# A change to a kernel

A Trainium2 kernel in Tile. Each change is traced through the code before it is run; then its result is given, and at the end why.

## The inputs

The reference program's inputs, by name, type and shape:

~~~text
x: float32 [16, 384, 16, 16]
L0_conv_qk_w: float32 [768, 384]
L0_conv_alpha: float32 [1, 12, 1, 1]
L0_conv_beta: float32 [1, 12, 1, 1]
L0_conv_gamma: float32 [1, 12, 1, 1]
L1_conv_dw_w: float32 [384, 1, 7, 7]
L1_conv_dw_b: float32 [384]
L1_conv_ln_g: float32 [384]
L1_conv_ln_b: float32 [384]
L1_conv_w1: float32 [384, 1536]
L1_conv_b1: float32 [1536]
L1_conv_grn_g: float32 [1536]
L1_conv_grn_b: float32 [1536]
L1_conv_w2: float32 [1536, 384]
L1_conv_b2: float32 [384]
L2_conv_fusion_w: float32 [384, 768]
L2_conv_fusion_b: float32 [384]
L2_conv_ln_w: float32 [384]
L2_conv_ln_b: float32 [384]
L3_conv_bn1_w: float32 [384]
L3_conv_bn1_b: float32 [384]
L3_conv_bn1_m: float32 [384]
L3_conv_bn1_v: float32 [384]
L3_conv_cw1: float32 [384, 384]
L3_conv_cb1: float32 [384]
L3_conv_dw: float32 [384, 1, 3, 3]
L3_conv_db: float32 [384]
L3_conv_bn2_w: float32 [384]
L3_conv_bn2_b: float32 [384]
L3_conv_bn2_m: float32 [384]
L3_conv_bn2_v: float32 [384]
L3_conv_cw2: float32 [384, 384]
L3_conv_cb2: float32 [384]
L3_conv_qkv_w: float32 [1152, 384]
L3_conv_proj_w: float32 [384, 384]
L3_conv_proj_b: float32 [384]
L3_conv_ln_w: float32 [384]
L3_conv_ln_b: float32 [384]
L3_conv_mlp_w1: float32 [384, 1536]
L3_conv_mlp_b1: float32 [1536]
L3_conv_mlp_w2: float32 [1536, 384]
L3_conv_mlp_b2: float32 [384]
~~~

## The kernel

This version passes the check below. Parts that the changes do not touch are left out, as marked.

~~~python
from contextlib import ExitStack
import concourse.bass as bass
import concourse.tile as tile
from concourse import mybir
from concourse.bass import ts
from concourse.masks import make_identity
from concourse._compat import with_exitstack
F32 = mybir.dt.float32
AF = mybir.ActivationFunctionType
ALU = mybir.AluOpType
AX = mybir.AxisListType
PSUM = bass.MemoryType.PSUM
P = 128
C = 384
NC = C // P
NB = 2
NF = 8
HW = 16
S = HW * HW
N = NF * S
HD = 32
NPAIR = C // (2 * HD)
FF = 4 * C
NFC = FF // P
BLK = 512
NBLK = N // BLK
NIP = NBLK
NQC = N // P
ADDS = ((4, 4, 4, 4), (4, 4, 4, 4))
XB, YB, SB = 12, 2, 22
TB = BLK // P
RB = 2 * HW
HD3 = 48
MOST = 1e18
NJ = 4
PJ = 2 * HD3
NZ = PJ + 2
_VECS = [
    ("alpha", 1), ("beta", 1), ("gamma", 1),
    ("L1_dw_w", 49), ("L1_dw_b", 1), ("L1_ln_g", 1), ("L1_ln_b", 1), ("L1_b2", 1),
    ("L2_fusion_b", 1), ("L2_ln_w", 1), ("L2_ln_b", 1),
    ("L3_bn1_w", 1), ("L3_bn1_b", 1), ("L3_bn1_m", 1), ("L3_bn1_v", 1), ("L3_cb1", 1),
    ("L3_dw", 9), ("L3_db", 1),
    ("L3_bn2_w", 1), ("L3_bn2_b", 1), ("L3_bn2_m", 1), ("L3_bn2_v", 1), ("L3_cb2", 1),
    ("L3_proj_b", 1), ("L3_ln_w", 1), ("L3_ln_b", 1), ("L3_mlp_b2", 1),
]
_WIDE = ["L1_b1", "L1_grn_g", "L1_grn_b", "L3_mlp_b1"]
_COL, _NCOL = {}, 0
for _name, _n in _VECS:
    _COL[_name] = (_NCOL, _n)
    _NCOL += NC * _n
for _name in _WIDE:
    _COL[_name] = (_NCOL, 1)
    _NCOL += NFC
class InOrder:
    def __init__(self, tc, engine):
        self.tc, self.engine, self.last = tc, engine, None
    def __getattr__(self, name):
        make = getattr(self.engine, name)
        def pinned(*args, **kw):
            self.last = self.tc.keep_in_program_order(make(*args, **kw))
            return self.last
        return pinned
class Op:
    def __init__(self, engine, length, after=(), takes=(), gives=(), makes=None, lag=0.15, table=None):
        self.engine, self.length, self.after, self.lag = engine, length, after, lag
        self.takes, self.gives, self.makes, self.table = takes, gives, makes, table
        self.ready = None
class Plan:
    def __init__(self, room):
        self.room = {tag: [0.0] * n for tag, n in room.items()}
        self.free_at = {e: 0.0 for e in ("PE", "ACT", "DVE", "SP")}
        self.made, self.table = {}, None
    def start(self, op):
        at = self.free_at.get(op.engine, 0.0)
        for a in op.after:
            a = a if isinstance(a, Op) else self.made.get(a)
            if a is None or a.ready is None:
                return None
            at = max(at, a.ready)
        for tag, n in op.takes:
            free = self.room[tag]
            if len(free) < n:
                return None
            at = max(at, free[n - 1])
        if op.table and op.table != self.table:
            at += 1.3
        return at
    def run(self, op):
        at = self.start(op)
        assert at is not None
        for tag, n in op.takes:
            del self.room[tag][:n]
        if op.engine:
            self.free_at[op.engine] = at + op.length
        op.ready = at + op.length + op.lag
        for tag, n in op.gives:
            self.room[tag] = sorted(self.room[tag] + [op.ready] * n)
        if op.makes:
            self.made[op.makes] = op
        self.table = op.table or self.table
    def level(self):
        at = max(self.free_at.values())
        self.free_at = {e: at for e in self.free_at}
    def step(self, task):
        if task.head is None or self.start(task.head) is None:
            return False
        self.run(task.head)
        task.advance()
        return True
    def all(self, tasks, slack):
        while True:
            starts = []
            for t in tasks:
                at = None if t.head is None else self.start(t.head)
                if at is not None:
                    starts.append((at, t.rank, t))
            if not starts:
                assert all(t.head is None for t in tasks), [t.name for t in tasks if t.head]
                return
            first = min(starts, key=lambda s: s[:2])[0] + slack
            self.step(min((s for s in starts if s[0] <= first), key=lambda s: (s[1], s[0]))[2])
class Task:
    def __init__(self, name, rank, ops):
        self.name, self.rank, self.ops = name, rank, ops
        self.head = next(ops, None)
    def advance(self):
        self.head = next(self.ops, None)
def channel_means(nc, pool, X, cols, b):
    parts = pool.tile([P, NC, NBLK], F32, tag="parts", name=f"parts_{b}")
    for n in range(NBLK):
        nc.vector.tensor_reduce(parts[:, :, n], X[b][n], AX.X, ALU.add)
    gm = pool.tile([P, NC], F32, tag="gm", name=f"gm_{b}")
    nc.vector.tensor_reduce(gm, parts, AX.X, ALU.add)
    nc.vector.scalar_tensor_tensor(gm, gm, -1.0 / N, cols("gamma"), ALU.mult, ALU.mult)
    return gm
def attention_general(tc, X, L0, block, col, cols, ident, first_loads):
    nc = tc.nc
    with ExitStack() as actx:
        wqp = actx.enter_context(tc.tile_pool(name="wqp", bufs=1))
        wqk_sb = wqp.tile([P, NC, 2, C], F32, name="wqk_sb")
        first_loads(wqk_sb)
        vp = actx.enter_context(tc.tile_pool(name="vp", bufs=NQC))
        qkp = actx.enter_context(tc.tile_pool(name="qkp", bufs=2))
        ep = actx.enter_context(tc.tile_pool(name="ep", bufs=2))
        np_ = actx.enter_context(tc.tile_pool(name="np", bufs=4))
        sp = actx.enter_context(tc.tile_pool(name="sp", bufs=2))
        ps1 = actx.enter_context(tc.tile_pool(name="ps1", bufs=2, space=PSUM))
        ps2 = actx.enter_context(tc.tile_pool(name="ps2", bufs=2, space=PSUM))
        psa = actx.enter_context(tc.tile_pool(name="psa", bufs=2, space=PSUM))
        def bank(name):
            return ps1.tile([P, BLK], F32, tag="bank", name=name)
        for b in range(NB):
            V = []
            for t in range(NQC):
                pt = bank(f"vt_{b}_{t}")
                for c in range(NC):
                    nc.tensor.transpose(
                        pt[:, ts(c, P)], X[b][t // TB][:, c, ts(t % TB, P)], ident
                    )
                v = vp.tile([P, NPAIR, 3, HD], F32, tag="v", name=f"v_{b}_{t}")
                nc.gpsimd.memset(v[:, :, 1, :], 1.0)
                nc.vector.tensor_copy(
                    v[:, :, ::2, :],
                    pt[:, :C].rearrange("p (r j d) -> p r j d", j=2, d=HD),
                )
                V.append(v)
            gm = channel_means(nc, sp, X, cols, b)
            L0[b] = [block(f"l0_{b}_{n}") for n in range(NBLK)]
            va, dn = {}, {}
            for pr in range(NPAIR):
                g, half = pr // 2, pr % 2
                q = qkp.tile([P, N], F32, tag="q", name=f"q_{b}_{pr}")
                k = qkp.tile([P, N], F32, tag="k", name=f"k_{b}_{pr}")
                for n in range(NBLK):
                    pp = bank(f"qk_{b}_{pr}_{n}")
                    for w in range(2):
                        for c in range(NC):
                            nc.tensor.matmul(
                                pp[ts(w, 2 * HD), :],
                                wqk_sb[:, c, w, ts(pr, 2 * HD)],
                                X[b][n][:, c, :],
                                start=(c == 0),
                                stop=(c == NC - 1),
                            )
                    for j in range(2):
                        nc.scalar.activation(
                            q[64 * j : 64 * j + HD, ts(n, BLK)],
                            pp[HD * j : HD * (j + 1), :],
                            AF.Copy,
                            scale=HD**-0.5,
                        )
                        nc.vector.tensor_copy(
                            k[64 * j : 64 * j + HD, ts(n, BLK)],
                            pp[64 + HD * j : 64 + HD * (j + 1), :],
                        )
                for j in range(2):
                    nc.gpsimd.memset(k[64 * j + HD : 64 * j + HD + 1, :], 1.0)
                mx = sp.tile([P, 2 * NQC, NBLK], F32, tag="mx", name=f"mx_{b}_{pr}")
                for t in range(NQC):
                    for n in range(NBLK):
                        for j in range(2):
                            sc = bank(f"sc_{b}_{pr}_{t}_{n}_{j}")
                            rows = slice(64 * j, 64 * j + HD)
                            nc.tensor.matmul(
                                sc, q[rows, ts(t, P)], k[rows, ts(n, BLK)], start=True, stop=True
                            )
                            nc.vector.tensor_reduce(
                                mx[:, j * NQC + t, n : n + 1], sc, AX.X, ALU.max
                            )
                nm = sp.tile([P, 2 * NQC], F32, tag="nm", name=f"nm_{b}_{pr}")
                nc.vector.tensor_reduce(nm, mx, AX.X, ALU.max, negate=True)
                nmp = bank(f"nmp_{b}_{pr}")
                nc.tensor.transpose(nmp[: 2 * NQC, :P], nm, ident)
                nmT = sp.tile([2 * NQC, P], F32, tag="nmT", name=f"nmT_{b}_{pr}")
                nc.vector.tensor_copy(nmT, nmp[: 2 * NQC, :P])
                for j in range(2):
                    nc.sync.dma_start(
                        q[64 * j + HD : 64 * j + HD + 1, :].rearrange(
                            "o (t p) -> o t p", p=P
                        ),
                        nmT[ts(j, NQC), :],
                    )
                for n in range(NBLK):
                    av = psa.tile([P, BLK], F32, tag="av", name=f"av_{b}_{pr}_{n}")
                    for t in range(NQC):
                        st = ps2.tile([P, 2, BLK], F32, tag="st", name=f"st_{b}_{pr}_{n}_{t}")
                        for j in range(2):
                            rows = slice(64 * j, 64 * j + HD + 1)
                            nc.tensor.matmul(
                                st[:, j, :],
                                k[rows, ts(t, P)],
                                q[rows, ts(n, BLK)],
                                start=True,
                                stop=True,
                            )
                        e = ep.tile([P, 2, BLK], F32, tag="e", name=f"e_{b}_{pr}_{n}_{t}")
                        nc.scalar.activation(e, st, AF.Exp)
                        for j in range(2):
                            nc.tensor.matmul(
                                av[ts(j, 64), :],
                                V[t][:, pr, j : j + 2, :].rearrange("p o d -> p (o d)"),
                                e[:, j, :],
                                start=(t == 0),
                                stop=(t == NQC - 1),
                            )
                    if half == 0:
                        va[n] = np_.tile([P, BLK], F32, tag="va", name=f"va_{b}_{g}_{n}")
                        dn[n] = np_.tile([P, BLK], F32, tag="dn", name=f"dn_{b}_{g}_{n}")
                    for j in range(2):
                        at = slice(64 * half + HD * j, 64 * half + HD * (j + 1))
                        nc.scalar.copy(va[n][at, :], av[96 * j : 96 * j + HD, :])
                        nc.scalar.copy(dn[n][at, :], av[HD * (j + 1) : HD * (j + 2), :])
                    if half == 1:
                        xg = np_.tile([P, BLK], F32, tag="xg", name=f"xg_{b}_{g}_{n}", bufs=1)
                        nc.scalar.activation(
                            xg,
                            X[b][n][:, g, :],
                            AF.Identity,
                            scale=col("alpha", g),
                            bias=gm[:, g : g + 1],
                        )
                        nc.vector.reciprocal(dn[n], dn[n])
                        nc.vector.tensor_tensor(va[n], va[n], dn[n], ALU.mult)
                        nc.vector.scalar_tensor_tensor(
                            L0[b][n][:, g, :], va[n], col("beta", g), xg, ALU.mult, ALU.add
                        )
def attention(tc, X, L0, block, small, col, cols, ident, ones, load_qk, banks, fill, bound):
    nc = tc.nc
    pe, act, dve = (InOrder(tc, e) for e in (nc.tensor, nc.scalar, nc.vector))
    units = [(b, g) for b in range(NB) for g in range(NC)]
    with ExitStack() as actx:
        pool = lambda name, bufs, **kw: actx.enter_context(tc.tile_pool(name=name, bufs=bufs, **kw))
        wqk_sb = pool("wqp", 1).tile([P, NC, 2, C], F32, name="wqk_sb")
        load_qk(wqk_sb)
        ep = pool("ep", 8)
        sp = pool("sp", 4)
        op = pool("op", 2)
        pst = pool("pst", 3, space=PSUM)
        pacc = pool("pacc", 1, space=PSUM)
        def bank2(name):
            return pst.tile([P, 2, BLK], F32, tag="st", name=name)
        banks.append(lambda name: bank2(name)[:, 0, :])
        fill(-1)
        def projections(b, g):
            made = {w: [None] * NBLK for w in "qkv"}
            u = b * NC + g
            def qk(j, n):
                w = "qk"[j]
                pp = bank2(f"p{w}_{u}_{n}")
                for c in range(NC):
                    pe.matmul(
                        pp[:, 0, :],
                        wqk_sb[:, c, j, ts(g, P)],
                        X[b][n][:, c, :],
                        start=(c == 0),
                        stop=(c == NC - 1),
                    )
                o = made[w][n] = small(f"{w}_{u}_{n}")
                (act.copy if j == 0 else dve.tensor_copy)(o, pp[:, 0, :])
            def values(n):
                pp = bank2(f"pv_{u}_{n}")
                for t in range(TB):
                    pe.transpose(pp[:, 0, ts(t, P)], X[b][n][:, g, ts(t, P)], ident)
                o = made["v"][n] = small(f"v_{u}_{n}")
                act.copy(o, pp[:, 0, :])
            step = lambda f, *a: lambda: f(*a)
            early = [step(qk, 1, 0), step(qk, 0, 0), step(values, 0)]
            for n in range(1, NBLK):
                early += [step(qk, 1, n), step(values, n)]
            late = [step(qk, 0, n) for n in range(1, NBLK)]
            return made, early, late
        due = {}
        def unit(u, made, gm):
            b, g = units[u]
            q, keys, v = made["q"], made["k"], made["v"]
            adds = ADDS[b]
            acc, sums, rs = {}, {}, {}
            def scores(n, t):
                es = []
                for i in range(2):
                    es.append(ep.tile([P, 2, BLK], F32, tag="e", name=f"e_{u}_{n}_{t}_{i}"))
                sts = [bank2(f"st_{u}_{n}_{t}_{i}") for i in range(2)]
                for h in range(4):
                    rows = slice(HD * h, HD * (h + 1))
                    pe.matmul(
                        sts[h // 2][:, h % 2, :],
                        keys[t // TB][rows, ts(t % TB, P)],
                        q[n][rows, :],
                        start=True,
                        stop=True,
                    )
                for i in range(2):
                    act.activation(es[i], sts[i], AF.Exp, scale=HD**-0.5)
                return es
            def weighted(n, t, es):
                if t == 0:
                    acc["av"] = pacc.tile([P, BLK], F32, tag="av", name=f"av_{u}_{n}")
                for h in range(4):
                    pe.matmul(
                        acc["av"][HD * h : HD * (h + 1), :],
                        v[t // TB][:, (t % TB) * P + HD * h : (t % TB) * P + HD * (h + 1)],
                        es[h // 2][:, h % 2, :],
                        start=(t == 0),
                        stop=(t == NQC - 1),
                    )
                at = t % adds[n]
                for i in range(2):
                    if at == 0:
                        sums[i] = es[i]
                    elif at == 1:
                        s = sp.tile([P, 2, BLK], F32, tag="s", name=f"s_{u}_{n}_{t}_{i}")
                        dve.tensor_tensor(s, sums[i], es[i], ALU.add)
                        sums[i] = s
                    else:
                        dve.tensor_tensor(sums[i], sums[i], es[i], ALU.add)
                k = (u * NBLK + n) * NQC + t
                if at == adds[n] - 1:
                    parts = 1 if t == NQC - 1 else adds[n]
                    for i in range(parts):
                        due.setdefault(k + 2 + i, []).append(
                            lambda i=i, summed=dict(sums): weights(
                                n, t, summed, ts(i, BLK // parts)
                            )
                        )
                for f in due.pop(k, ()):
                    f()
                if t == NQC - 1:
                    va = op.tile([P, BLK], F32, tag="va", name=f"va_{u}_{n}")
                    act.activation(va, acc["av"], AF.Copy, scale=1.0)
                    xg = op.tile([P, BLK], F32, tag="xg", name=f"xg_{u}_{n}")
                    act.activation(
                        xg, X[b][n][:, g, :], AF.Identity, scale=col("alpha", g), bias=gm
                    )
                    due[k + 2].append(lambda: finish(n, va, xg))
                    due.setdefault(k + 5, []).append(lambda: reciprocals(n))
            def weights(n, t, summed, at):
                if t == adds[n] - 1 and at.start == 0:
                    acc["dn"] = pacc.tile([P, BLK], F32, tag="dn", name=f"dn_{u}_{n}")
                for h in range(4):
                    pe.matmul(
                        acc["dn"][HD * h : HD * (h + 1), at],
                        ones[:, :HD],
                        summed[h // 2][:, h % 2, at],
                        start=(t == adds[n] - 1 and at.start == 0),
                        stop=(t == NQC - 1),
                    )
            def finish(n, va, xg):
                if g == 0:
                    L0[b][n] = block(f"l0_{b}_{n}")
                k = u * NBLK + n
                r = op.tile([P, BLK], F32, tag="r", name=f"r_{u}_{n}")
                act.activation(r, acc["dn"], AF.Identity, accum_out=bound[:, 0, k : k + 1])
                dve.reciprocal(r, r)
                rs[n] = r
                dve.tensor_tensor(va, va, r, ALU.mult)
                dve.scalar_tensor_tensor(
                    L0[b][n][:, g, :], va, col("beta", g), xg, ALU.mult, ALU.add
                )
            def reciprocals(n):
                k = u * NBLK + n
                junk = op.tile([P, BLK], F32, tag="junk", name=f"junk_{u}_{n}", bufs=1)
                act.activation(junk, rs.pop(n), AF.Identity, accum_out=bound[:, 1, k : k + 1])
            return scores, weighted
        gms = {0: channel_means(nc, op, X, cols, 0)}
        made, early, late_steps = projections(*units[0])
        for s in early:
            s()
        before = None
        for u, (b, g) in enumerate(units):
            steps = late_steps
            if b not in gms:
                gms[b] = channel_means(nc, op, X, cols, b)
            scores, weighted = unit(u, made, gms[b][:, g : g + 1])
            if u + 1 < len(units):
                made, early, late_steps = projections(*units[u + 1])
                steps = steps + early
            for n in range(NBLK):
                for t in range(NQC):
                    es = scores(n, t)
                    if before:
                        before()
                    before = lambda f=weighted, a=(n, t, es): f(*a)
                    if t % 4 == 0 and steps:
                        steps.pop(0)()
                    fill((u * NBLK + n) * NQC + t)
            assert not steps
        before()
        for k in sorted(due):
            for f in due[k]:
                f()
        banks.pop()
@with_exitstack
def conv_seq_kernel(
    ctx: ExitStack,
    tc: tile.TileContext,
    x: bass.AP,
    wqk: bass.AP,
    vecs: bass.AP,
    w1: bass.AP,
    w2: bass.AP,
    fusion_wT: bass.AP,
    cw1T: bass.AP,
    cw2T: bass.AP,
    qkv_wT: bass.AP,
    proj_wT: bass.AP,
    mlp_w1: bass.AP,
    mlp_w2: bass.AP,
    masks: bass.AP,
    out: bass.AP,
    unsafe,
):
    nc = tc.nc
    fast = unsafe is not None
    const = ctx.enter_context(tc.tile_pool(name="const", bufs=1))
    blocks = ctx.enter_context(tc.tile_pool(name="blocks", bufs=XB))
    def block(name, tag="x"):
        return blocks.tile([P, NC, BLK], F32, tag=tag, name=name, bufs=XB if tag == "x" else YB)
    X = {b: [block(f"x_{b}_{n}") for n in range(NBLK)] for b in range(NB)}
    vec = const.tile([P, _NCOL], F32, name="vec")
    mk = const.tile([P, NZ + PJ], F32, name="mk")
    def load_x(b, n):
        nc.sync.dma_start(X[b][n], x[:, b, ts(n, BLK)].rearrange("(c p) n -> p c n", p=P))
    def load_qk(t, groups=range(NC)):
        for g in groups:
            for j in range(2):
                nc.sync.dma_start(
                    t[:, :, j, ts(g, P)], wqk[:, j, ts(g, P)].rearrange("(c p) o -> p c o", p=P)
                )
    def first_loads(t):
        load_qk(t, [0])
        for n in range(NBLK):
            load_x(0, n)
        load_qk(t, range(1, NC))
        nc.sync.dma_start(mk, masks)
        for n in range(NBLK):
            load_x(1, n)
    nc.scalar.dma_start(vec, vecs)
    ident = const.tile([P, P], F32, name="ident")
    make_identity(nc, ident)
    ones = const.tile([P, P], F32, name="ones")
    nc.vector.memset(ones, 1.0)
    def col(name, c, k=0):
        at, n = _COL[name]
        return vec[:, at + c * n + k : at + c * n + k + 1]
    def cols(name, n=NC):
        at, _ = _COL[name]
        return vec[:, at : at + n]
    def constant(value, name):
        t = const.tile([P, 1], F32, name=name)
        nc.vector.memset(t, value)
        return t
    eps6, eps5 = constant(1e-6, "eps6"), constant(1e-5, "eps5")
    minus1, half1 = constant(-1.0, "minus1"), constant(0.5, "half1")
    bn = []
    for k, bias in (("L3_bn1_", None), ("L3_bn2_", "L3_db")):
        sc = const.tile([P, NC], F32, name=f"sc_{k}")
        sh = const.tile([P, NC], F32, name=f"sh_{k}")
        nc.scalar.activation(sc, cols(k + "v"), AF.Sqrt, bias=eps5)
        nc.vector.reciprocal(sc, sc)
        nc.vector.tensor_tensor(sc, sc, cols(k + "w"), ALU.mult)
        if bias is None:
            nc.vector.tensor_scalar(sh, cols(k + "m"), -1.0, None, ALU.mult)
        else:
            nc.vector.tensor_tensor(sh, cols(bias), cols(k + "m"), ALU.subtract)
        nc.vector.tensor_tensor(sh, sh, sc, ALU.mult)
        nc.vector.tensor_tensor(sh, sh, cols(k + "b"), ALU.add)
        bn.append((sc, sh))
    (sc1, sh1), (sc2, sh2) = bn
    dw3 = const.tile([P, NC, 9], F32, name="dw3")
    nc.vector.tensor_tensor(
        dw3,
        cols("L3_dw", 9 * NC).rearrange("p (c k) -> p c k", k=9),
        sc2.unsqueeze(2).to_broadcast([P, NC, 9]),
        ALU.mult,
    )
    fb = const.tile([P, NC], F32, name="fb")
    cb1 = const.tile([P, NC], F32, name="cb1")
    bound = const.tile([P, 2, NB * NC * NBLK], F32, name="bound")
    pe, act, dve = (InOrder(tc, e) for e in (nc.tensor, nc.scalar, nc.vector))
    banks = []
    pools = {}
    def open_pool(name, bufs, **kw):
        pools[name] = ctx.enter_context(tc.tile_pool(name=name, bufs=bufs, **kw))
    def small(name):
        return pools["s"].tile([P, BLK], F32, tag="s", name=name)
    def mm(name):
        return banks[-1](name)
    def load(pool, name, src, shape, pn=P):
        t = pools[pool].tile([P, *shape], F32, tag=pool, name=name)
        nc.sync.dma_start(t[:pn], src.rearrange("(k p) o -> p k o", p=pn))
        return t
    def vector(n, **kw):
        return Op("DVE", 0.1 + 0.00104 * n, **kw)
    def scalar(n, **kw):
        return Op("ACT", 0.3 + 0.0007 * n, **kw)
    def tensor(n, **kw):
        return Op("PE", 0.00168 * n, **kw)
    plan = Plan({"s": SB, "mm": 8, "x": XB - 2 * NBLK, "y": YB, "wa": NC, "wb": NC})
    L0 = {b: [None] * NBLK for b in range(NB)}
    Y, W = {}, {}
    FG = FF // NC
    NG = FG // P
    def weights(pool, w, k, first):
        yield Op("SP", 2.5, takes=[(pool, 1)], makes=(pool, first, k), lag=0.0 if pool == "wa" and first + k == 0 else 3.0)
        W[pool, first, k] = (
            load(pool, f"{pool}_{first}_{k}", w[:, ts(k, FG)], (NC, FG))
            if pool == "wa"
            else load(pool, f"{pool}_{first}_{k}", w[ts(k, FG), :], (NG, C))
        )
    def middle_weights():
        W["fw"] = []
        for k in range(2):
            yield Op("SP", 2.0, makes=("fw", k), lag=3.0)
            W["fw"].append(load("wm", f"fw_{k}", fusion_wT[ts(k, C), :], (NC, C)))
        for name, src in (("ca", cw1T), ("cb", cw2T)):
            yield Op("SP", 2.0, makes=name, lag=3.0)
            W[name] = load("wm", name, src, (NC, C))
        W["qkv"] = []
        for k in range(3):
            yield Op("SP", 2.0, makes=("qkv", k), lag=3.0)
            W["qkv"].append(load("wm", f"qkv_{k}", qkv_wT[:, ts(k, C)], (NC, C)))
        yield Op("SP", 2.0, makes="pw", lag=3.0)
        W["pw"] = load("wp", "pw", proj_wT, (NJ, C), pn=PJ)
    def fusion_bias():
        yield tensor(NC, takes=[("mm", 1)])
        pm = mm("pm")
        pe.matmul(pm[:, :NC], ones, cols("L2_fusion_b"), start=True, stop=True)
        fm = pools["tiny"].tile([P, 1], F32, tag="fm1", name="fm1")
        yield vector(NC, gives=[("mm", 1)])
        dve.tensor_reduce(fm, pm[:, :NC], AX.X, ALU.add)
        yield vector(NC)
        dve.scalar_tensor_tensor(
            fb, fm.to_broadcast([P, NC]), -1.0 / C, cols("L2_fusion_b"), ALU.mult, ALU.add
        )
    def prepare():
        for k in range(2):
            fw = pools["tiny"].tile([P, NC], F32, tag="fm", name=f"fm_{k}")
            yield vector(NC * C, after=[("fw", k)])
            dve.tensor_reduce(fw, W["fw"][k], AX.X, ALU.add)
            yield vector(NC)
            dve.tensor_scalar(fw, fw, 1.0 / C, None, ALU.mult)
            yield vector(NC * C, makes=("fw ready", k))
            dve.tensor_tensor(
                W["fw"][k], W["fw"][k], fw.unsqueeze(2).to_broadcast([P, NC, C]), ALU.subtract
            )
        yield tensor(9 * 200, after=["ca"], takes=[("mm", 1)])
        pb = mm("pb1")
        for c in range(NC):
# ... lines 590 to 597 left out
        yield vector(NC, gives=[("mm", 1)])
        dve.tensor_tensor(cb1, pb[:, :NC], cols("L3_cb1"), ALU.add)
        yield vector(NC * C, makes="ca ready")
        dve.tensor_tensor(
            W["ca"], W["ca"], sc1.unsqueeze(2).to_broadcast([P, NC, C]), ALU.mult
        )
    def safety():
        yield vector(2 * NB * NC * NBLK)
        top = pools["tiny"].tile([P, 1], F32, tag="top", name="top")
        dve.tensor_reduce(top, bound, AX.XY, ALU.max)
        yield tensor(P, takes=[("mm", 1)])
        pt = mm("pt")
        pe.transpose(pt[:1, :P], top, ident)
        yield vector(P, gives=[("mm", 1)])
        flag = pools["tiny"].tile([1, 1], F32, tag="flag", name="flag")
        dve.tensor_reduce(flag, pt[:1, :P], AX.X, ALU.max)
        yield vector(1)
        dve.tensor_scalar(flag, flag, MOST, None, ALU.is_gt)
        yield vector(1)
        dve.tensor_copy(unsafe, flag)
    def depthwise(y, src, weight, bias, taps, last, **kw):
# ... lines 619 to 623 left out
        for dy in range(-r, r + 1):
            h0, h1 = max(0, -dy), HW - max(0, dy)
            for dx in range(-r, r + 1):
# ... lines 627 to 632 left out
                dve.scalar_tensor_tensor(
# ... lines 634 to 636 left out
                    o,
                    ALU.mult,
                    ALU.add,
                )
    def convolutions():
        todo = [(0, 0, 0), (0, 1, 0), (0, 0, 1), (0, 0, 2), (0, 1, 1), (0, 1, 2)]
        todo += [(b, i, c) for b in range(NB) for i in range(NBLK) for c in range(NC)][YB * NC :]
        for b, i, c in todo:
            if c == 0:
# ... lines 646 to 649 left out
            yield from depthwise(
                Y[b, i][:, c, :],
                L0[b][i][:, c, :],
                lambda k: col("L1_dw_w", c, k),
                col("L1_dw_b", c),
                7,
                ("y", b, i, c),
            )
    def paired(t):
        return t.rearrange("p (s f) -> p s f", f=2)
    def wide(t):
        return t.unsqueeze(1).to_broadcast([P, NC, BLK])
    def centred(d, src, name, after):
        a = vector(BLK, after=after, takes=[("s", 3)])
        yield a
        s = [small(f"s{k}_{name}") for k in range(NC)]
        dve.tensor_tensor(s[0], src[:, 0, :], src[:, 1, :], ALU.add)
        a = vector(BLK)
        yield a
        dve.tensor_tensor(s[0], s[0], src[:, 2, :], ALU.add)
        m = tensor(BLK, after=[a], takes=[("mm", 1)])
        yield m
# ... lines 672 to 674 left out
        yield a
        dve.scalar_tensor_tensor(d, wide(su), -1.0 / C, src, ALU.mult, ALU.add)
        return s, a
    def scaled(d, eps, name, after, s=None):
        sq = []
        for c in range(NC):
            sq.append(scalar(BLK, after=after, takes=[("s", 3)] if c == 0 and not s else []))
            yield sq[c]
            if not s:
                s = [small(f"s{k}_{name}") for k in range(NC)]
            act.activation(s[c], d[:, c, :], AF.Square)
        for c in range(1, NC):
            a = vector(BLK, after=sq[: c + 1])
            yield a
            dve.tensor_tensor(s[0], s[0], s[c], ALU.add)
        m = tensor(BLK, after=[a], takes=[("mm", 1)])
        yield m
# ... lines 692 to 700 left out
        yield a
        dve.tensor_tensor(d, d, wide(s[1]), ALU.mult)
        return a
    def affine(d, w, b, after):
        made = []
        for c in range(NC):
            made.append(scalar(BLK, after=[after]))
            yield made[c]
            act.activation(
                d[:, c, :], d[:, c, :], AF.Identity, scale=col(w, c), bias=col(b, c)
            )
        return made
    def hidden(d, first, bias, name, after, turn, done, last, extra=None):
        hid, made = [], []
        for f in range(NFC):
# ... lines 716 to 735 left out
            yield g
            act.activation(h, ph, AF.Gelu, bias=cols(bias, NFC)[:, f : f + 1])
            hid.append(h)
            made.append(g)
# ... lines 740 to 742 left out
    def second(hid, first, name, ready, last, before=None):
# ... lines 744 to 765 left out
    def layer1(b, i):
# ... lines 767 to 771 left out
        gx = pools["tiny"].tile([P, 2, NFC], F32, tag="gx", name=f"gx_{n}")
        squares = []
        def norms(f, h):
            for k in range(2):
                sq = Op("ACT", 0.6)
                yield sq
                junk = pools["tiny"].tile([P, S], F32, tag="junk", name=f"junk_{n}_{f}_{k}", bufs=1)
                act.activation(
                    junk, paired(h)[:, :, k], AF.Square, accum_out=gx[:, k, f : f + 1]
                )
            squares.append(sq)
        hid, _ = yield from hidden(
            y, 2 * b, "L1_b1", n, ds, order[b, i, 0], ("hid", b, i, 0), i == NBLK - 1, norms
        )
# ... lines 786 to 790 left out
        gs = pools["tiny"].tile([P, 2], F32, tag="gs", name=f"gs_{n}")
        dve.tensor_reduce(gs, gx, AX.X, ALU.add)
        m = tensor(120, after=[a], takes=[("mm", 1)])
        yield m
# ... lines 795 to 798 left out
        gm = pools["tiny"].tile([P, 2], F32, tag="gmean", name=f"gmean_{n}")
        dve.tensor_scalar(gm, pg[:, :2], 1.0 / FF, 1e-6, ALU.mult, ALU.add)
        dve.reciprocal(gm, gm)
        for k in range(2):
            dve.scalar_tensor_tensor(
                gx[:, k, :],
                gx[:, k, :],
                gm[:, k : k + 1],
                cols("L1_grn_g", NFC),
                ALU.mult,
                ALU.mult,
            )
        dve.tensor_scalar(gx, gx, 1.0, None, ALU.add)
        def normed(f):
            a = Op("ACT", 2 * 0.45, after=[ready])
            yield a
            for k in range(2):
                h = paired(hid[f])[:, :, k]
                act.activation(
# ... lines 818 to 820 left out
                    scale=gx[:, k, f : f + 1],
                    bias=cols("L1_grn_b", NFC)[:, f : f + 1],
                )
            return a
        po, m = yield from second(hid, 2 * b, n, None, i == NBLK - 1, normed)
        for c in range(NC):
# ... lines 827 to 829 left out
            xv = L0[b][i][:, c, :]
            dve.scalar_tensor_tensor(xv, po[c], col("L1_b2", c), xv, ALU.add, ALU.add)
    def centred_later(n, b, i):
        a = Op(None, 0.0, after=[("y", b, i, c) for c in range(NC)], lag=0.0)
        yield a
        return (yield from centred(Y[b, i], Y[b, i], n, [a]))
    def sobel(xv, t, ex, ey, after):
        rows = lambda t: t.rearrange("p c (h w) -> p (c h) w", w=RB)
        xs, tr = rows(xv), rows(t)
        n = NC * BLK
        yield vector(n, after=after)
# ... lines 841 to 843 left out
        yield vector(2 * NC * HW)
        dve.tensor_scalar(tr[:, :, RB - 2 :], xs[:, :, RB - 4 : RB - 2], -1.0, None, ALU.mult)
        yield vector(NC * RB)
        dve.tensor_scalar(ex[:, :, :RB], t[:, :, :RB], 2.0, None, ALU.mult)
        yield vector(n)
        dve.scalar_tensor_tensor(
            ex[:, :, RB:], t[:, :, RB:], 2.0, t[:, :, : BLK - RB], ALU.mult, ALU.add
        )
        x = vector(n)
        yield x
        dve.tensor_tensor(ex[:, :, : BLK - RB], ex[:, :, : BLK - RB], t[:, :, RB:], ALU.add)
        yield vector(2 * NC * HW)
        dve.tensor_scalar(tr[:, :, :2], xs[:, :, :2], 2.0, None, ALU.mult)
        yield vector(n)
        dve.scalar_tensor_tensor(
            tr[:, :, 2:], xs[:, :, 2:], 2.0, xs[:, :, : RB - 2], ALU.mult, ALU.add
        )
        yield vector(n)
        dve.tensor_tensor(tr[:, :, : RB - 2], tr[:, :, : RB - 2], xs[:, :, 2:], ALU.add)
        yield vector(n)
        dve.tensor_tensor(
# ... lines 865 to 870 left out
        dve.tensor_scalar(
            ey[:, :, BLK - RB :], t[:, :, BLK - 2 * RB : BLK - RB], -1.0, None, ALU.mult
        )
        return x, y
    def layer2(b, i):
# ... lines 876 to 881 left out
        made = []
        for c in range(NC):
            for k, e in enumerate((ex, ey)):
                m = tensor(
                    NC * BLK,
# ... lines 887 to 910 left out
        yield vector(NC * BLK, after=[g], gives=[("x", 3)], makes=("x2", b, i))
        dve.tensor_tensor(xv, xv, t, ALU.add)
    def layer3a(b, i):
        n = f"l3a_{b}_{i}"
# ... lines 915 to 917 left out
        made = []
# ... lines 919 to 933 left out
        for c in range(NC):
            yield from depthwise(
                g[:, c, :],
                h[:, c, :],
                lambda k: dw3[:, c, k : k + 1],
                sh2[:, c : c + 1],
                3,
# ... lines 941 to 943 left out
        for c in range(NC):
# ... lines 945 to 959 left out
            xv = L0[b][i][:, c, :]
            dve.scalar_tensor_tensor(xv, pd, col("L3_cb2", c), xv, ALU.add, ALU.add)
    def phi(o, t, s, pn, m):
        s = s[:pn, : t.shape[-1]]
        a = scalar(BLK, after=[m], gives=[("mm", 1)])
        yield a
        act.activation(s, t, AF.Square, bias=minus1[:pn])
        a = scalar(BLK, after=[a], table="exp")
        yield a
        act.activation(o, s, AF.Exp, scale=-0.5, bias=half1[:pn])
        return a
    def layer3b(b, i):
# ... lines 972 to 978 left out
        for k in range(2):
# ... lines 980 to 1028 left out
            dve.tensor_tensor(
                kv[:PJ, :, :NZ],
                pkv[:PJ, :, :NZ],
                mk[:PJ, :NZ].unsqueeze(1).to_broadcast([PJ, NJ, NZ]),
                ALU.mult,
            )
            kvs.append(kv)
# ... lines 1036 to 1075 left out
        for j in range(NJ):
# ... lines 1077 to 1092 left out
            yield a
            dve.tensor_tensor(qp[j][:PJ], pn[:PJ], zs[:PJ], ALU.mult)
            ao.append(a)
        for c in range(NC):
# ... lines 1097 to 1108 left out
            xc = xv[:, c, :]
            dve.scalar_tensor_tensor(xc, pp, col("L3_proj_b", c), xc, ALU.add, ALU.add)
    def layer3c(b, i):
        n = f"l3c_{b}_{i}"
# ... lines 1113 to 1119 left out
        hid, made = yield from hidden(
            d, 2 * b + 1, "L3_mlp_b1", n, ds, order[b, i, 1], ("hid", b, i, 1), last
        )
        po, m = yield from second(hid, 2 * b + 1, n, made, last)
        for c in range(NC):
# ... lines 1125 to 1132 left out
            dve.scalar_tensor_tensor(
                o, po[c], col("L3_mlp_b2", c), L0[b][i][:, c, :], ALU.add, ALU.add
            )
            yield Op("SP", 0.1, after=[a], gives=[("s", 1)], lag=2.5)
            nc.sync.dma_start(out[b, i, ts(c, P), :], o)
    turns = [(b, i, k) for b in range(NB) for k in range(2) for i in range(NBLK)]
    order = {t: (("hid", *turns[k - 1]) if k else None) for k, t in enumerate(turns)}
    bias = Task("bias", 0, fusion_bias())
    conv = Task("conv", 90, convolutions())
    def chain(*parts):
        for p in parts:
            yield from p
    tasks = []
    for b in range(NB):
        for i in range(NBLK):
            tasks.append(Task(f"mid_{b}_{i}", 10, chain(layer2(b, i), layer3a(b, i), layer3b(b, i))))
# ... lines 1149 to 1151 left out
    if fast:
        open_pool("s", SB)
        open_pool("tiny", 2)
        def fill(t):
            if t < 0:
                while plan.step(bias):
                    pass
            if ("y", 0, YB - 1, NC - 1) not in plan.made:
                if t >= 2 * TB * TB and t % 8:
                    assert plan.step(conv)
            elif t % 2:
                plan.step(lead)
        attention(
            tc, X, L0, block, small, col, cols, ident, ones, first_loads, banks, fill, bound
        )
    else:
        attention_general(tc, X, L0, block, col, cols, ident, first_loads)
        open_pool("s", SB)
        open_pool("tiny", 2)
# ... lines 1171 to 1175 left out
    banks[:] = [lambda name: pools["mm"].tile([P, BLK], F32, tag="mm", name=name)]
    if not fast:
        while plan.step(bias):
            pass
    plan.level()
    sets = [(w1, w2), (mlp_w1, mlp_w2)] * NB
    def mlp_weights(pool, which):
        return Task(
            f"{pool}_{which[0]}",
            0,
            chain(
                *(
                    weights(pool, sets[s][pool == "wb"], k, s)
                    for s in which
                    for k in range(NC)
                )
            ),
        )
    loads = [mlp_weights("wa", [0]), mlp_weights("wb", [0]), Task("wm", 0, middle_weights())]
    loads += [mlp_weights(pool, range(1, 2 * NB)) for pool in ("wa", "wb")]
    tasks = loads + [Task("prepare", 1, prepare())] + tasks + [conv]
    if fast:
        tasks.append(Task("safety", 99, safety()))
    plan.all(tasks, 0.2)
_OUT = ((NB, NIP, C, BLK), "float32")
def _layout(i):
    import numpy as np
    def rows(v):
        return np.ascontiguousarray(v)
    a = {}
    x = np.asarray(i["x"]).reshape(NB, NIP, 2, C, HW, HW)
    a["x"] = rows(x.transpose(3, 0, 1, 4, 5, 2)).reshape(C, NB, N)
    a["wqk"] = rows(np.asarray(i["L0_conv_qk_w"]).T).reshape(C, 2, C)
    def perch(name):
        v = np.asarray(i[name])
        if name in ("L0_conv_alpha", "L0_conv_beta", "L0_conv_gamma"):
            v = np.repeat(v.reshape(-1), HD)
        v = v.reshape(-1, P, v.size // (NFC * P if v.size == FF else C))
        return v.transpose(1, 0, 2).reshape(P, -1)
    full = {n: "L0_conv_" + n for n in ("alpha", "beta", "gamma")}
    names = [n for n, _ in _VECS] + _WIDE
    a["vecs"] = rows(
# ... lines 1218 to 1236 left out
def kernel(**inputs):
# ... lines 1238 to 1242 left out
    for name, a in _layout(inputs).items():
        arrays[f"in_{name}_dram"] = a
        args.append(
            nc.dram_tensor(
# ... lines 1247 to 1250 left out
    args.append(
        nc.dram_tensor(
# ... lines 1253 to 1255 left out
    with tile.TileContext(nc) as tc:
        with tc.tile_pool(name="choice", bufs=1) as pool:
            unsafe = pool.tile([1, 1], mybir.dt.int32, name="unsafe")
# ... lines 1259 to 1263 left out
    got = np.asarray(r.results[0]["out_0_dram"])
    got = got.reshape(NB, NIP, C, HW, HW, 2).transpose(0, 1, 5, 2, 3, 4)
    return np.ascontiguousarray(got).reshape(NB * NF, C, HW, HW)
~~~

## The check

Each version is built for the chip and then run in the instruction-level simulator with its race detector on. The run must end, and the outputs must be finite and agree with the reference within bounds. A version can fail by a data race, a semaphore race, a deadlock, NaN or inf, wrong values, a read of memory that it has not written, or a refusal by the build. The simulator fills memory that was never written with NaN and refuses most reads of bytes that still belong to an earlier tile. Tile gives a tile its slot at its first write; tiles of one tag take their slots in the order in which the code first writes them, while other ready work may be reordered; a deadlock over slots is found when the kernel is built.

## Change 1, to the kernel above

~~~diff
--- before.py
+++ after.py
@@ -126,14 +126,15 @@
         self.head = next(ops, None)
     def advance(self):
         self.head = next(self.ops, None)
-def channel_means(nc, pool, X, cols, b):
+def channel_means(dve, pool, X, cols, b):
     parts = pool.tile([P, NC, NBLK], F32, tag="parts", name=f"parts_{b}")
-    for n in range(NBLK):
-        nc.vector.tensor_reduce(parts[:, :, n], X[b][n], AX.X, ALU.add)
     gm = pool.tile([P, NC], F32, tag="gm", name=f"gm_{b}")
-    nc.vector.tensor_reduce(gm, parts, AX.X, ALU.add)
-    nc.vector.scalar_tensor_tensor(gm, gm, -1.0 / N, cols("gamma"), ALU.mult, ALU.mult)
-    return gm
+    def part(n):
+        dve.tensor_reduce(parts[:, :, n], X[b][n], AX.X, ALU.add)
+    def whole():
+        dve.tensor_reduce(gm, parts, AX.X, ALU.add)
+        dve.scalar_tensor_tensor(gm, gm, -1.0 / N, cols("gamma"), ALU.mult, ALU.mult)
+    return gm, [*(lambda n=n: part(n) for n in range(NBLK)), whole]
 def attention_general(tc, X, L0, block, col, cols, ident, first_loads):
     nc = tc.nc
     with ExitStack() as actx:
@@ -165,7 +166,9 @@
                     pt[:, :C].rearrange("p (r j d) -> p r j d", j=2, d=HD),
                 )
                 V.append(v)
-            gm = channel_means(nc, sp, X, cols, b)
+            gm, steps = channel_means(nc.vector, sp, X, cols, b)
+            for s in steps:
+                s()
             L0[b] = [block(f"l0_{b}_{n}") for n in range(NBLK)]
             va, dn = {}, {}
             for pr in range(NPAIR):
@@ -402,16 +405,17 @@
                 junk = op.tile([P, BLK], F32, tag="junk", name=f"junk_{u}_{n}", bufs=1)
                 act.activation(junk, rs.pop(n), AF.Identity, accum_out=bound[:, 1, k : k + 1])
             return scores, weighted
-        gms = {0: channel_means(nc, op, X, cols, 0)}
+        means = [channel_means(dve, op, X, cols, b) for b in range(NB)]
+        for b, (_, steps) in enumerate(means):
+            for i, s in enumerate(steps):
+                due[b * NC * NBLK * NQC - 36 * b + 4 * i + 2] = [s]
         made, early, late_steps = projections(*units[0])
         for s in early:
             s()
         before = None
         for u, (b, g) in enumerate(units):
             steps = late_steps
-            if b not in gms:
-                gms[b] = channel_means(nc, op, X, cols, b)
-            scores, weighted = unit(u, made, gms[b][:, g : g + 1])
+            scores, weighted = unit(u, made, means[b][0][:, g : g + 1])
             if u + 1 < len(units):
                 made, early, late_steps = projections(*units[u + 1])
                 steps = steps + early
~~~

### Trace

1. The diff, hunk by hunk.
- `channel_means` takes `dve` in place of `nc`. It still makes the tiles `parts` ([P, 3, 4]) and `gm` ([P, 3]), but now returns `gm` with a list of closures: one `part(n)` per block, then `whole`.
- `attention_general` passes `nc.vector` and pool `sp`, and calls every closure at once.
- `attention` makes both batches' tiles in pool `op` (tags `parts` and `gm`, 2 bufs each) and puts the closures in `due` under the key `b * NC * NBLK * NQC - 36 * b + 4 * i + 2`.
- The unit loop drops the lazy `gms[b]` call and passes `means[b][0][:, g : g + 1]` to `unit`.

2. Constants. `S = 256` and `N = 8 * 256 = 2048`, so `NBLK = 2048 // 512 = 4` and `NQC = 2048 // 128 = 16`. `NC = 3`. Each batch's list has 4 parts and `whole`, five closures, with i = 0..4.

3. General path. `for s in steps: s()` runs right after the call, so four reduces, the final reduce and the scaling are issued before `L0[b]` and before `xg` reads `gm[:, g : g + 1]`. The operations and their order match the removed body, with `nc.vector` as the engine object. The name `steps` is not otherwise used in that function. This path closes on `s()` preceding the first read of `gm`.

4. Closures and names. Does `lambda n=n: part(n)` bind late? No, the default argument fixes n at 0, 1, 2, 3. `whole` closes over the `parts` and `gm` of its own call, so batch 0 and batch 1 stay apart. In `attention`, `due = {}` stands above `def unit`, hence before `due[...] = [s]`. The loop variables `b`, `steps` and `s` are rebound later, but `[s]` holds the function object itself. No name is undefined.

5. Slots. `op = pool("op", 2)` gives two buffers to tag `parts` and two to tag `gm`. There are exactly two tiles of each tag (b = 0, 1), so neither waits for a release, and the tags existed before with the same bufs. Space does not grow.

6. Keys for batch 0: 0 - 0 + 4i + 2 = 2, 6, 10, 14, 18. The parts run at 2, 6, 10 and 14, and `whole` runs at 18. Keys for batch 1: 3 * 4 * 16 = 192, minus 36 is 156, so 158, 162, 166, 170 for the parts and 174 for `whole`.

7. Can those keys collide with later insertions and lose work? With `adds[n] = 4`, weights are added by `due.setdefault(k + 2 + i, []).append(...)`. At t = 3 this reaches keys 5, 6, 7, 8. Key 6 already holds `part(1)`, and `setdefault` keeps the list and appends. At t = 15, `parts = 1` gives key 17, and `due[k + 2].append(lambda: finish(...))` finds that list. Nothing assigns over an existing list, since the means go in first. Every popped key is consumed by `for f in due.pop(k, ())`.

8. Where is `gm` read? Only in `weighted`, under `if t == NQC - 1`: `act.activation(xg, X[b][n][:, g, :], AF.Identity, scale=col("alpha", g), bias=gm)`. The counter is `k = (u * NBLK + n) * NQC + t`. Question: does `whole` always come earlier in the program than that line?

9. Batch 0 first trip: u = 0, n = 0, t = 15 gives k = (0 * 4 + 0) * 16 + 15 = 15. By then the pops at k = 2, 6, 10 and 14 have issued the four `part` reduces. `whole` waits under key 18, which is u = 0, n = 1, t = 2. So the activation at k = 15 is written three steps ahead of both `dve.tensor_reduce(gm, parts, AX.X, ALU.add)` and the scaling.

10. Could the delay through `before` reverse this? `before = lambda f=weighted, a=(n, t, es): f(*a)` delays each `weighted` call by one score step, but `due.pop(k, ())` is inside the same `weighted`, with the same k. Calls go in the order k = 0, 1, 2, and so on, so k = 15 stays before k = 18. The pop also precedes the `xg` block within one call, so key 15 or below would have sufficed; 18 does not.

11. Is there any other writer of `gm_0`? In `channel_means` only the two lines inside `whole` name `gm`. The eager call `gms = {0: channel_means(nc, op, X, cols, 0)}` that wrote it is removed, and nothing replaces it ahead of the loop. Tile derives dependencies from access history, so a read that precedes the first write has no producer to wait for; the later write becomes a write-after-read. `act` is an `InOrder` wrapper, so the activation is held to its program position among the ScalarE instructions.

12. Middle trip: u = 0, n = 1, t = 15 is k = 31, after 18, so `gm_0` is written there. Only the very first `xg` (block 0, group 0, batch 0) is early. It feeds `L0[0][0][:, 0, :]` through `scalar_tensor_tensor(..., xg, ALU.mult, ALU.add)`.

13. Batch 1: the first read is at u = 3, n = 0, t = 15, k = 3 * 64 + 15 = 207. `whole` is at 174, so this batch is ordered. Its reads of `X[1][n]` at 158 to 170 come long after `load_x(1, n)` in `first_loads`.

14. Does moving the reduces later clash with the reuse of `X[0]`? `blocks` has 12 slots of tag `x`: 8 for X and 4 for `L0[0]`. `L0[1]` tiles need released X slots from u = 3 on, k of at least 192, while the last batch-0 part is at k = 14. No cycle arises on `dve`.

15. Weighing. The tile `gm_0` has no written bytes when the activation at k = 15 reads it, on every schedule, because program order itself places the read first. Its slot is given only at the first write, so the read meets a tile without a slot or bytes never written. NaN in `xg`, and onward in L0, would be the consequence downstream of that same read. A builder refusal is a lesser alternative. The remaining places close. The forecast is a read of memory never written, at the first `xg` activation.

Verdict before the run: it reads memory that it has not written, or goes out of bounds (chance of passing: 3 in 100).

### Result

The version read memory that it had not written, or went out of bounds.

~~~text
RuntimeError: Attempt to read data for sbuf tensor gm_0_158 (id: 34) accessed memory that's uninitialized
~~~

## Trying a fix

Step 9 found this fault. The message's `gm_0_158` is its `gm_0`; the suffix 158 and id 34 are labels, not key 158. The repair must put batch 0's `whole` at key 15 or below; tightening the spacing `4 * i` in the changed key line supplies that.

~~~diff
--- before.py
+++ after.py
@@ -409,5 +409,5 @@
         for b, (_, steps) in enumerate(means):
             for i, s in enumerate(steps):
-                due[b * NC * NBLK * NQC - 36 * b + 4 * i + 2] = [s]
+                due[b * NC * NBLK * NQC - 36 * b + 3 * i + 2] = [s]
         made, early, late_steps = projections(*units[0])
         for s in early:
~~~

Batch 0's keys become 2, 5, 8, 11 and 14, so `whole` writes `gm_0` before the read at k = 15. Batch 1's become 158, 161, 164, 167 and 170, before 207. Shared keys such as 5, 161 and 164 only gain appended work, since the means enter `due` first. No tile or buffer is added, and the four blocks of `X[0]` are already read by `early`. A hidden second fault remains a small risk. Chance of passing: 94 in 100.

The patched version passed the check.

The pass confirms that moving `whole` to key 14, ahead of k = 15, cures the fault; it does not show the patched version on a chip, where it was not run. No extra order is added: the reduces stay spread over the steps, three keys apart instead of four. Batch 1 was already in order, and its shift to end at 170 was not needed. The printed code shows no second place to mend.

## Why change 1 failed

A tile must be written, in program order, before it is read; Tile has no producer to order an earlier read after. That this read of unwritten bytes is refused is the checker's rule, and the missed order is in the code. The message names no instruction, so the first `xg` as reader comes from the code. Before the change, `gms = {0: channel_means(nc, op, X, cols, 0)}` ahead of the loop protected it.

A chip would be harmed too (not run): the bias would be whatever bytes lie there, and `xg` is added into `L0[0][0][:, 0, :]`.

The trace in hindsight. Steps 9 and 10 decided it and hold: the keys compared, and the delay through `before` shown not to change the order.

Step 8, "Only in `weighted`", is false: `whole` also reads `gm` in `scalar_tensor_tensor(gm, gm, ...)`, after its own first write.

Step 11, "only the two lines inside `whole` name `gm`", is false: `gm = pool.tile(...)` and `return gm, [...]` name it too; the two lines are the only ones that write it.

Neither touches the finding. The result settles the doubt in step 15 about a builder refusal: the program was built, and the read was caught as uninitialized data. The pass of the patched version agrees with step 10 that a key of 15 or below suffices.

To carry over. When eager work is turned into closures keyed by a step counter, compute the key of the last closure, the one that writes the result, and compare it with the counter at the first read, for each batch.
